# A change to a kernel

A Trainium2 kernel in raw Bass. Each change is traced through the code before it is run; then its result is given, and at the end why.

## The inputs

From the reference program:

~~~python
kernel_name = 'mk_lm_tower_d1_tok_ids1024_r4_3f8f19'
~~~

The reference program's inputs, by name, type and shape:

~~~text
x: int32 [32, 512]
L0_tok_tok_table: float32 [8000, 256]
L0_tok_pos_table: float32 [512, 256]
L0_tok_seg_table: float32 [2, 256]
L0_attn_wq: float32 [256, 256]
L0_attn_wk: float32 [256, 256]
L0_attn_wv: float32 [256, 256]
L0_attn_wgq: float32 [256, 128]
L0_attn_wgk: float32 [256, 128]
L0_attn_wgv: float32 [256, 128]
L0_attn_r_out_w: float32 [128, 256]
L0_attn_gate_local_w: float32 [16, 16]
L0_attn_gate_remote_w: float32 [16, 16]
L0_attn_w_out: float32 [256, 256]
L0_ffn_centroids: float32 [8, 256]
L0_ffn_ln_g: float32 [256]
L0_ffn_ln_b: float32 [256]
L0_ffn_w1: float32 [8, 256, 1024]
L0_ffn_b1: float32 [8, 1024]
L0_ffn_w2: float32 [8, 1024, 256]
L0_ffn_b2: float32 [8, 256]
~~~

## The kernel

This version passes the check below. Parts that the changes do not touch are left out, as marked.

~~~python
from contextlib import ExitStack
import numpy as np
import concourse.bass as bass
from concourse import mybir
from concourse.alu_op_type import AluOpType as ALU
F32 = mybir.dt.float32
BF16 = mybir.dt.bfloat16
I32 = mybir.dt.int32
U32 = mybir.dt.uint32
ACT = mybir.ActivationFunctionType
AX = mybir.AxisListType
P = 128
D = 256
KC = D // P
H = 16
HD = D // H
LH = 8
LD = LH * HD
NL = 64
W = 64
SEP = 102
EPS = 1e-5
NEG = -1e30
G = 4
NU = 5
BITS = 4
RADIX = 1 << BITS
DIGITS = 32 // BITS
TAKEN = -3e38
GT = 4
AHEAD = 3
HB = 4
MB = 3
OW = HD + 1
RW = D + 2
def packed(a):
    bits = (np.ascontiguousarray(a.reshape(P, -1), np.float32).view(np.uint32) >> 16).astype(np.uint16)
    return bits.view(np.float32)
# ... lines 39 to 45 left out
    before = i[:, None] < i[None, :]
# ... lines 47 to 58 left out
    half, tile, lat = np.arange(2), np.arange(tiles), np.arange(NL)
# ... lines 60 to 67 left out
def tower(nc, ins, out, cin, din, widths, SEQS, S, V, F, E):
    TS = S // P
    TOK = SEQS * S
    NT = TOK // P
    C = TOK // E
    CT = C // P
    GR = CT // GT
    FC = F // P
    LC = min(8, NT // 8)
    LT = NT // LC
    assert S // NL * NL == S and TS == 4 and NT <= P and CT == GR * GT
    ctx = ExitStack()
    with ctx:
        attention = ExitStack()
        def sb(name, shape, dt=F32, stack=ctx):
            return stack.enter_context(nc.sbuf_tensor(name, shape, dt))
        def sba(name, shape, dt=F32):
            return sb(name, shape, dt, attention)
        def sem(name):
            return ctx.enter_context(nc.semaphore(name))
        h1_rows = nc.dram_tensor("h1_rows", [TOK, RW], F32, kind="Internal").ap()
        h1_tiles = h1_rows.rearrange("(n p) d -> p n d", p=P)
        banks = ctx.enter_context(nc.psum_tensor("banks", [P, 4, 512], F32))
        S_ps, T_ps = [banks[:, j, :] for j in (0, 1)], [banks[:, j, :] for j in (2, 3)]
        V_ps = ctx.enter_context(nc.psum_tensor("V_ps", [P, 512], F32))
        M_ps = [ctx.enter_context(nc.psum_tensor(f"M_ps{j}", [P, 512], F32)) for j in range(MB)]
# ... lines 94 to 114 left out
        mhalf = sb("mhalf", [P, 1])
# ... lines 116 to 120 left out
        cl = sb("cl", [P, H])
        h1 = sb("h1", [P, 2, RW])
        st1 = sb("st1", [P, 6])
        ve_all = sb("ve_all", [P, NT])
        rs_all = sb("rs_all", [P, NT])
        score = sb("score", [P, E, NT])
        digits = sb("digits", [P, DIGITS, RADIX - 1], I32)
        onesb = sb("onesb", [P, P], BF16)
# ... lines 129 to 154 left out
        idx_cur = sb("idx_cur", [P, CT], I32)
        b1_rows = sb("b1_rows", [E * FC, P])
        b1_all = sb("b1_all", [P, E, FC])
        ve2 = sb("ve2", [P, 2, GT])
        rs2 = sb("rs2", [P, 2, GT])
        r1 = sb("r1", [P, GT])
        nmr = sb("nmr", [P, 2, GT])
        wq = sba("wq", [P, KC, D])
        wk = sba("wk", [P, KC, D])
        wvg = sba("wvg", [P, KC, D + 2 * H + E])
# ... lines 165 to 216 left out
        hrow = sb("hrow", [P, 2, GT, RW])
        y2 = sb("y2", [P, 2, D])
# ... lines 219 to 230 left out
        s_used = sem("s_used")
        s_next = sem("s_next")
        s_cur = sem("s_cur")
        s_gr = [sem(f"s_gr{q}") for q in range(GT)]
        s_var2 = sem("s_var2")
        s_rs2 = sem("s_rs2")
        s_scales = sem("s_scales")
        s_scaled = sem("s_scaled")
        s_y2 = sem("s_y2")
        s_yT = sem("s_yT")
# ... lines 241 to 276 left out
        s_h1out = [sem(f"s_h1out{j}") for j in range(2)]
        s_var1 = sem("s_var1")
        s_rs1 = sem("s_rs1")
        s_std = sem("s_std")
        s_v = sem("s_v")
        def stand(eng):
            eng.sem_inc(s_stand, 1)
        TAKER = {"ET": "A", "RT": "A", "RO": "D", "MT": "A", "WO": "D", "MX": "A",
# ... lines 285 to 297 left out
        MAKE = ("ET", "Q", "K", "G", "PK", "PV", "V")
        TAIL = {"VAL": 6, "RT": 7, "RO": 7, "MT": 8, "WO": 8}
        EMBED_AT, IDX_AT, POOL_AT, NORM_AT = {5: 0, 6: 1, 7: 2, 8: 3}, 4, 2, {6: 0, 7: 1, 8: 2, 9: 3}
        def lag(task):
            name, t = task
            return (TAIL[name] + 2 * t) // len(plan) if name in TAIL else 0
# ... lines 304 to 330 left out
            def here(self, task):
                return task in self.tasks
            def bank(self, task):
                return M_ps[(self.parity + self.tasks.index(task)) % MB]
            def done(self, task):
                if task in self.tasks:
                    return self.n0 + (self.tasks.index(task) + 1)
                return self.n0 - (len(self.prev) - self.prev.index(task) - 1)
            def free(self, eng, task):
                k = self.tasks.index(task) - MB
                if k >= 0:
                    e, count = TAKER[self.tasks[k][0]], self.out(self.tasks[k])
                elif self.prev:
                    e = TAKER[self.prev[k][0]]
                    count = self.before[e] - sum(TAKER[x[0]] == e for x in self.prev[len(self.prev) + k + 1:])
                else:
                    return
                eng.wait_ge(s_mA if e == "A" else s_mD, count)
            def out(self, task, reader=None):
                e = TAKER[task[0]]
                if task in self.tasks and (reader is None or self.tasks.index(task) < self.tasks.index(reader)):
                    k = self.tasks.index(task)
                    return self.before[e] + sum(TAKER[x[0]] == e for x in self.tasks[:k + 1])
                return self.out_before(task)
            def out_before(self, task):
                e = TAKER[task[0]]
                k = self.prev.index(task)
                return self.before[e] - sum(TAKER[x[0]] == e for x in self.prev[k + 1:])
            def end(self, e):
                return self.before[e] + sum(TAKER[x[0]] == e for x in self.tasks)
        LOADS = 20
        block = ctx.enter_context(nc.Block())
        @block.sync
        def _(sp):
# ... lines 365 to 384 left out
            def store(b, q):
                m = Misc(b, q % 2)
                for half in plan:
                    for task in half:
                        name, s = task
                        if name == "MX" and m.here(task):
                            sp.wait_ge(s_mA, m.out(task))
                            for j in range(2):
                                if s == 0:
                                    sp.dma_start(Gq[q % 2][HD * (1 - j)::32, j, :].rearrange("p (t k) -> p t k", t=TS),
                                                 lowl[j::2, :, :]).then_inc(s_low[s], 16)
                                else:
                                    sp.dma_start(Qt[q % 2][HD * (1 - j)::32, j, :, (s - 1) * P:s * P],
                                                 low[(s - 1) % 2][j::2, :, :]).then_inc(s_low[s], 16)
                    for task in half:
                        name, t = task
                        if name == "WO" and m.here(task):
                            sp.wait_ge(s_var1, TS * (b - lag(task)) + t + 1)
                            sp.dma_start(h1_tiles[:, bass.ds(TS * (b - lag(task)) + t, 1), :],
                                         h1[:, t % 2, :].unsqueeze(1)).then_inc(s_h1out[t % 2], 16)
            store(0, 0)
            store(1, 1)
# ... lines 407 to 409 left out
            for b in range(SEQS - 2, SEQS + 1):
                store(b, b % HB)
            sp.wait_ge(s_h1out[0], 16 * (NT // 2 + 1))
            sp.wait_ge(s_h1out[1], 16 * (NT // 2 + 1))
            for t in range(TS):
                sp.wait_ge(s_rows[t], 16 * (SEQS + 1))
            w1_v = ins["w1"].rearrange("e (c p) f -> p e c f", p=P)
            w2_v = ins["w2"].rearrange("e (m p) d -> p e m d", p=P)
            sp.dma_start(w1[:, :, :], w1_v[:, 0, :, :]).then_inc(s_w1, 16)
            sp.dma_start(w2[:, :, :], w2_v[:, 0, :, :]).then_inc(s_w2, 16)
            sp.dma_start(b2[:, :], ins["b2"][0:1, :].to_broadcast([P, D])).then_inc(s_b2, 16)
            with sp.Fori(0, E - 1) as e:
# ... lines 422 to 430 left out
        def pool_gather_rows(pool, n, t):
            if not (isinstance(n, int) and n == 0):
                pool.wait_ge(s_h0, TS * n + t - TS + 1)
            pool.wait_ge(s_idx, n + 1)
            stand(pool)
            nc.gpsimd.indirect_dma_start(
                rows[:, t, :], None, ins["tok_table"],
                bass.IndirectOffsetOnAxis(idx_now[:, t:t + 1], 0)).then_inc(s_rows[t], 16)
        def pool_norm(pool, n, t, hb, m):
            pool.wait_ge(s_var0, TS * n + t + 1)
            nc.gpsimd.tensor_tensor(out=rs0[:, t:t + 1], in0=ve0[:, t:t + 1], in1=mhalf[:, :],
                                    op=ALU.pow).then_inc(s_rs0, 1)
            pool.wait_ge(s_rs0, TS * n + t + 1)
            if m is not None:
                pool.wait_ge(s_misc, m.done(("ET", t)))
            stand(pool)
            nc.gpsimd.tensor_tensor(out=std0[:, hb, t:t + 1], in0=ve0[:, t:t + 1], in1=rs0[:, t:t + 1],
                                    op=ALU.mult).then_inc(s_std, 1)
            nc.gpsimd.tensor_scalar(xn[:, t, :], hres[:, hb, t, :], mv0[:, t, 0:1], rs0[:, t:t + 1],
                                    ALU.subtract, ALU.mult).then_inc(s_xn, 1)
        def pool_gather(pool, gi, q, idx, col):
            pool.wait_ge(s_fin, max(GT * gi, 1) if isinstance(gi, int) else GT * gi)
            stand(pool)
            half = (col // GT) % 2
            nc.gpsimd.indirect_dma_start(
                hrow[:, half, q, :], None, h1_rows,
                bass.IndirectOffsetOnAxis(idx[:, col:col + 1], 0)).then_inc(s_gr[q], 16)
        def pool_expert(pool, e, last):
            for g in range(GR):
                gi = GR * e + g
                if g + 1 < GR:
                    for q in range(GT):
                        pool_gather(pool, gi + 1, q, idx_next if g == 0 else idx_cur, (g + 1) * GT + q)
                elif not last:
                    pool.wait_ge(s_next, e + 2)
                    for q in range(GT):
                        pool_gather(pool, gi + 1, q, idx_next, q)
                if g > 0:
                    pool.wait_ge(s_out[1], 16 * (GT // 2 * gi))
                    pool.sem_inc(s_free, 1)
                if g + 1 < GR:
                    pool_power(pool, gi + 1)
                for q in range(GT):
                    if (g, q) == (0, 0):
                        pool.wait_ge(s_b2, 16 * e + 16)
                        pool.wait_ge(s_cur, e + 1)
                    if (g, q) == (GR - 1, 1) and not last:
                        pool_power(pool, gi + 1)
                    pool.wait_ge(s_fin, GT + GT * gi + q + 1)
                    nc.gpsimd.tensor_tensor(out=orow[:, q % 2, :], in0=orow[:, q % 2, :], in1=b2[:, :],
                                            op=ALU.add).then_inc(s_add, 1)
                    pool.wait_ge(s_add, GT * gi + q + 1)
                    stand(pool)
                    nc.gpsimd.indirect_dma_start(
                        out, bass.IndirectOffsetOnAxis(idx_cur[:, g * GT + q:g * GT + q + 1], 0),
                        orow[:, q % 2, :], None).then_inc(s_out[q % 2], 16)
                    done = ([q - 1] if q else []) + ([q] if (g, q) == (GR - 1, GT - 1) else [])
                    for r in done:
                        pool.wait_ge(s_out[r % 2], 16 * (GT // 2 * gi + r // 2 + 1))
                    if done:
                        pool.sem_inc(s_free, len(done))
        def pool_power(pool, gi):
            pool.wait_ge(s_var2, gi + 1)
            nc.gpsimd.tensor_tensor(out=rs2[:, :, :], in0=ve2[:, :, :],
                                    in1=mhalf[:, :].unsqueeze(2).to_broadcast([P, 2, GT]), op=ALU.pow).then_inc(s_rs2, 1)
        @block.gpsimd
        def _(pool):
            nc.gpsimd.memset(mhalf[:, :], -0.5).then_inc(s_mh, 1)
            pool.wait_ge(s_mh, 1)
            for t in range(TS):
                pool_gather_rows(pool, 0, t)
            for t in range(TS):
                pool_gather_rows(pool, 1, t)
            for t in range(TS):
                pool_norm(pool, 0, t, 0, None)
            for t in range(TS):
                pool_gather_rows(pool, 2, t)
            for t in range(TS):
                pool_norm(pool, 1, t, 1, Misc("head"))
            def sequence(b, q):
                m = Misc(b, q % 2)
                ahead = not isinstance(b, int) or b + 2 < SEQS
                for n, half in enumerate(plan):
                    if ahead and n in EMBED_AT:
                        pool_gather_rows(pool, b + 3, EMBED_AT[n])
                    if ahead and n in NORM_AT:
                        pool_norm(pool, b + 2, NORM_AT[n], (q + 2) % HB, m)
            sequence(0, 0)
            sequence(1, 1)
            with pool.Fori(0, (SEQS - 4) // HB) as i:
                for r in range(HB):
                    sequence(HB * i + 2 + r, (2 + r) % HB)
            for b in range(SEQS - 2, SEQS + 1):
                sequence(b, b % HB)
            pool.wait_ge(s_h1out[0], 16 * (NT // 2 + 1))
            pool.wait_ge(s_h1out[1], 16 * (NT // 2 + 1))
            pool.wait_ge(s_var1, NT)
            nc.gpsimd.tensor_tensor(out=rs_all[:, :], in0=ve_all[:, :], in1=mhalf[:, :].to_broadcast([P, NT]),
                                    op=ALU.pow).then_inc(s_rs1, 1)
            pool.wait_ge(s_next, 1)
            for q in range(GT):
                pool_gather(pool, 0, q, idx_next, q)
            pool_power(pool, 0)
            with pool.Fori(0, E - 1) as e:
                pool_expert(pool, e, False)
            pool_expert(pool, E - 1, True)
            for j in range(2):
                pool.wait_ge(s_out[j], 16 * (NT // 2))
        def act_misc(act, m, task, b, nx):
# ... lines 540 to 579 left out
            elif name == "V":
# ... lines 581 to 584 left out
                nc.scalar.activation(ga[nx][:, t, :], bank[:, D + 2 * H:D + 2 * H + E], ACT.Copy)
                nc.scalar.activation(gt[nx][:, t, :], bank[:, D:D + 2 * H], ACT.Tanh, scale=0.5).then_inc(s_mA, 1)
        def act_exp(act, k, u, pair):
            act.wait_ge(s_ST, 2 * k + pair + 1)
            dst = latT if u == 0 else probT[(u - 1) % 2]
            nc.scalar.activation(dst[:, 2 * pair:2 * pair + 2, :], banks[:, 2 * pair:2 * pair + 2, :],
                                 ACT.Exp).then_inc(s_exp, 1)
        def act_rows(act, gi, q, half):
            if q == 0:
                act.wait_ge(s_scales, gi + 1)
            if q >= 2:
                act.wait_ge(s_yT, GT * gi + q - 1)
            nc.scalar.activation(y2[:, q % 2, :], hrow[:, half, q, 0:D], ACT.Identity, scale=rs2[:, 0, q:q + 1],
                                 bias=nmr[:, 0, q:q + 1]).then_inc(s_y2, 1)
            nc.scalar.activation(hrow[:, half, q, 0:D], hrow[:, half, q, 0:D], ACT.Identity, scale=r1[:, q:q + 1],
                                 bias=nmr[:, 1, q:q + 1]).then_inc(s_scaled, 1)
        def act_group(act, gi, g):
            act_rows(act, gi, 0, g % 2)
            for q in range(GT):
                if q + 1 < GT:
                    act_rows(act, gi, q + 1, g % 2)
                act_transposed(act, gi, q, g)
        def act_transposed(act, gi, q, g):
            act.wait_ge(s_yT, GT * gi + q + 1)
            for c in range(KC):
                ins_ = nc.scalar.activation(hT[g % 2][:, c, q * P:(q + 1) * P], T_ps[q % 2][:, c * P:(c + 1) * P],
                                            ACT.Identity, scale=ln[:, c:c + 1], bias=ln[:, KC + c:KC + c + 1])
            ins_.then_inc(s_hT, 1)
        def act_expert(act, e, last):
            for g in range(GR):
                gi = GR * e + g
                if g == 0:
                    act.wait_ge(s_b1, e + 1)
                for m in range(FC):
                    act.wait_ge(s_l1, FC * gi + m + 1)
                    nc.scalar.activation(hid[:, m, :], S_ps[m % 2][:, 0:GT * P], ACT.Gelu_apprx_tanh,
                                         bias=b1[:, m:m + 1]).then_inc(s_hid, 1)
                if g + 1 < GR or not last:
                    act_group(act, gi + 1, g + 1 if g + 1 < GR else 0)
        @block.scalar
        def _(act):
            act.wait_ge(s_init, 3)
            m = Misc("head")
            for task in head_tasks:
                act_misc(act, m, task, None, 0)
            def sequence(b, q):
                m = Misc(b, q % 2)
                nx = 1 - q % 2
                for s in range(NU):
                    for task in plan[2 * s]:
                        act_misc(act, m, task, b, nx)
                    first, rest = plan[2 * s + 1][0], plan[2 * s + 1][1:]
                    run = m.old if s == 0 else m.new
                    if run:
                        act_exp(act, NU * b + s - 1, (s - 1) % NU, 0)
                    act_misc(act, m, first, b, nx)
                    if run:
                        act_exp(act, NU * b + s - 1, (s - 1) % NU, 1)
                    for task in rest:
                        act_misc(act, m, task, b, nx)
            sequence(0, 0)
            sequence(1, 1)
            with act.Fori(0, (SEQS - 4) // HB) as i:
                for r in range(HB):
                    sequence(HB * i + 2 + r, (2 + r) % HB)
            for b in range(SEQS - 2, SEQS + 1):
                sequence(b, b % HB)
            nc.scalar.activation(scr[:, :], c_ident[:, 0:1], ACT.Copy).then_inc(s_hid, 2)
            act_group(act, 0, 0)
            with act.Fori(0, E - 1) as e:
                act_expert(act, e, False)
            act_expert(act, E - 1, True)
# ... lines 657 to 710 left out
        LPS = M_ps[1][:, 0:2 * CT]
# ... lines 712 to 737 left out
        Q0 = FC
        pe_at = {(2, 1): [("ties", 0)], (2, 3): [("pos", 0)],
                 (2, Q0 + 1): [("list", 0)], (2, Q0 + 2): [("list", 1)], (2, Q0 + 3): [("list", 2)],
                 (3, 0): [("list", 3)], (3, 1): [("list", 4)], (3, 2): [("list", 5)], (3, 3): [("list", 6)],
                 (3, 5): [("list", 7)]}
        dve_at = {(2, 0): [("digit", 7), ("cut", 0)], (2, 2): [("ties", 0)], (2, 4): [("pos", 0)],
                  (2, 5): [("stats", 0)], (2, 6): [("list", 0)], (2, 7): [("scales", 0)], (2, Q0): [("places", 0)],
                  (2, Q0 + 1): [("list", 1)], (2, Q0 + 2): [("list", 2)], (2, Q0 + 3): [("list", 3)],
                  (3, 0): [("list", 4), ("list", 5), ("list", 6), ("list", 7), ("numbers", 0)],
                  (3, Q0 + 1): [("stats", 0)], (3, Q0 + 2): [("scales", 0)]}
        for g in range(2):
            for n, slot in enumerate((2, 5, Q0 + 1, Q0 + 3)):
                pe_at[g, slot] = [("radix", 4 * g + n)]
            dve_at[g, 0] = [("digit", 3)] * g + [("count", 4 * g)]
            dve_at[g, 3] = [("numbers now", 0)] * (g == 0) + [("digit", 4 * g), ("count", 4 * g + 1)]
            dve_at[g, 5] = [("stats", 0)]
            dve_at[g, 6] = [("digit", 4 * g + 1)]
            dve_at[g, 7] = [("scales", 0)]
            dve_at[g, Q0] = [("count", 4 * g + 2)]
            dve_at[g, Q0 + 2] = [("digit", 4 * g + 2), ("count", 4 * g + 3)]
        PE_PARTS = [("radix", k) for k in range(DIGITS)] + [("ties", 0), ("pos", 0)] + [("list", k) for k in range(LC)]
        DVE_PARTS = [(x, k) for k in range(DIGITS) for x in ("count", "digit")] + \
            [(x, 0) for x in ("cut", "ties", "pos", "places")] + [("list", k) for k in range(LC)] + [("numbers", 0)]
        def pe_rows(pe, gi, q):
            pe.wait_ge(s_y2, GT * gi + q + 1)
            if q >= 2:
                pe.wait_ge(s_hT, GT * gi + q - 1)
            else:
                pe.wait_ge(s_hid, 2)
            for c in range(KC):
                mm = nc.tensor.transpose(T_ps[q % 2][:, c * P:(c + 1) * P], y2[:, q % 2, c * P:(c + 1) * P], c_ident)
            mm.then_inc(s_yT, 1)
        def pe_expert(pe, e, last):
            for g in range(GR):
                gi = GR * e + g
# ... lines 773 to 937 left out
            def sequence(b, q):
                par = q % 2
                m = Misc(b, par)
                def half(n):
                    for task in plan[n]:
                        name, t = task
                        if name == "VAL":
                            if m.old if lag(task) else m.new:
                                if lag(task) == 0 and t == 0:
                                    pe.wait_ge(s_mA, m.out_before(("V", TS - 1)))
                                    pe.wait_ge(s_mD, m.out_before(("PV", 0)))
                                values(b - lag(task), (par + lag(task)) % 2, t)
                        else:
                            pe_misc(pe, m, task, b)
                for s in range(NU):
                    if m.new:
                        top_scores(m, b, par, s)
                    half(2 * s)
                    if m.old if s == 0 else m.new:
                        drained = 2 * (NU * b + s + 1) if m.new else 2 * NU * SEQS
                        if s == 0:
                            key_scores(b - 1, 1 - par, NU - 1, drained)
                        else:
                            key_scores(b, par, s - 1, drained)
                    half(2 * s + 1)
# ... lines 963 to 978 left out
        CH = {"n": 0}
        def chain(dve, ins_, base=0):
            CH["n"] += 1
            ins_.then_inc(s_v, 1)
            dve.wait_ge(s_v, base + CH["n"])
        def dve_indices(dve, n):
            for t in range(TS):
                if not (isinstance(n, int) and n == 0):
                    dve.wait_ge(s_rows[t], 16 * n)
            if not (isinstance(n, int) and n == 0):
                nc.vector.tensor_copy(seg_now[:, :].unsqueeze(2), seg_all[:, :, bass.ds(n - 1, 1)])
            nc.vector.tensor_copy(idx_now[:, :].unsqueeze(2), idx_all[:, :, bass.ds(n, 1)]).then_inc(s_idx, 1)
            dve.wait_ge(s_idx, n + 1)
# ... lines 992 to 1004 left out
        def dve_latents(dve, m, base):
            dve.wait_ge(s_mA, m.out(("ET", TS - 1)))
            chain(dve, nc.vector.tensor_reduce(
                xp[:, :, 0, :], x1T[:, :, :].rearrange("p c (n k) -> p c n k", n=NL), AX.X, ALU.add), base)
            nc.vector.tensor_copy(xp[:, :, 1, :], xp[:, :, 0, :]).then_inc(s_xp, 1)
        def dve_tops(dve, k, s):
            for pair in range(2):
                dve.wait_ge(s_S, 2 * k + pair + 1)
                width = H if s == 0 else 2 * G
                tops = mxl[:, pair * H:(pair + 1) * H] if s == 0 else mx[:, s % 2, pair * 2 * G:(pair + 1) * 2 * G]
                nc.vector.tensor_reduce(tops.rearrange("p (g h) -> p g h", g=2),
                                        banks[:, 2 * pair:2 * pair + 2, :].rearrange("p g (h k) -> p g h k", h=width // 2),
                                        AX.X, ALU.max).then_inc(s_max, 1)
        def dve_misc(dve, m, task, b, q, base):
# ... lines 1019 to 1032 left out
            elif name == "RO":
# ... lines 1034 to 1036 left out
                nc.vector.tensor_tensor(mix[:, :].rearrange("p (h d) -> p h d", h=H), loc[:, :, :], r2[:, :, :],
                                        ALU.add).then_inc(s_mix, 1)
            elif name == "WO":
                dve.wait_ge(s_h1out[t % 2], 16 * (TS // 2 * bt + t // 2) + 16)
                dve.wait_ge(s_std, TS * bt + t + 1)
                stand(dve)
                nc.vector.scalar_tensor_tensor(
# ... lines 1044 to 1046 left out
                nc.vector.tensor_tensor(h1[:, t % 2, 0:D], hres[:, (q - lag(task)) % HB, t, :],
                                        bank[:, 0:D], ALU.add).then_inc(s_mD, 1)
                dve.wait_ge(s_mD, m.out(task))
                chain(dve, nc.vector.bn_stats(st1[:, :], h1[:, t % 2, 0:D]), base)
                stand(dve)
                chain(dve, nc.vector.bn_aggr(h1[:, t % 2, D:RW], st1[:, :]), base)
                nc.vector.tensor_scalar(ve_all[:, bass.ds(TS * bt + t, 1)], h1[:, t % 2, D + 1:RW], 1.0 + EPS, EPS * EPS,
                                        ALU.mult, ALU.add).then_inc(s_var1, 1)
        def dve_outputs(dve, b, par, t, base):
            O = V_ps[:, 0:(H + LH) * OW].rearrange("p (h d) -> p h d", d=OW)
            dve.wait_ge(s_PV, TS * b + t + 1)
            nc.vector.tensor_scalar(sg[:, :], gt[par][:, t, :], 0.5, 0.5, ALU.mult, ALU.add)
            chain(dve, nc.vector.reciprocal(rc[:, :].unsqueeze(2), O[:, :, HD:OW]), base)
            nc.vector.tensor_tensor(rem[:, :, :], O[:, H:, 0:HD],
                                    rc[:, H:].unsqueeze(2).to_broadcast([P, LH, HD]), ALU.mult).then_inc(s_rem, 1)
            chain(dve, nc.vector.tensor_tensor(cl[:, :], rc[:, 0:H], sg[:, 0:H], ALU.mult), base)
            nc.vector.tensor_tensor(loc[:, :, :], O[:, 0:H, 0:HD],
                                    cl[:, :].unsqueeze(2).to_broadcast([P, H, HD]), ALU.mult).then_inc(s_O, 1)
        def dve_as_float(dve, src, dst, width, base):
            chain(dve, nc.vector.tensor_scalar(flip[:, 0:width], src, 31, -1 << 31,
                                               ALU.arith_shift_right, ALU.bitwise_or), base)
            chain(dve, nc.vector.scalar_tensor_tensor(out=dst, in0=src, scalar=0x7FFFFFFF, in1=flip[:, 0:width],
                                                      op0=ALU.bitwise_xor, op1=ALU.bitwise_xor), base)
        def dve_choice(dve, n, part, k, base):
# ... lines 1071 to 1091 left out
            elif part == "cut":
                dve_as_float(dve, thr[:, :], cval[:, 0:1], 1, base)
                T_ = cval[:, 0:1].bitcast(F32)
# ... lines 1095 to 1132 left out
            elif part == "numbers":
                dve.wait_ge(s_used, LC * n + LC)
                chain(dve, nc.vector.tensor_copy(rank[:, 0:CT], LPS[:, 0:CT]), base)
                nc.vector.tensor_tensor(idx_next[:, :], rank[:, 0:CT], LPS[:, CT:2 * CT], ALU.add).then_inc(s_next, 1)
        def dve_prefix(dve, base):
            totals = M_ps[0][:, P:P + NT]
            chain(dve, nc.vector.tensor_copy(rank[:, :], totals), base)
            chain(dve, nc.vector.tensor_tensor_scan(cum[:, :], rank[:, :], zeros[:, :], 0.0, ALU.add, ALU.add), base)
            chain(dve, nc.vector.tensor_tensor(cum[:, :], cum[:, :], rank[:, :], ALU.subtract), base)
            chain(dve, nc.vector.tensor_tensor(rank[:, :], cum[:, :], M_ps[0][:, 0:NT], ALU.add), base)
        def dve_stats(dve, gi, half, base):
            if not (isinstance(gi, int) and gi == 0):
                dve.wait_ge(s_scaled, GT * gi)
            for q in range(GT):
                dve.wait_ge(s_gr[q], 16 * gi + 16)
            stand(dve)
            spread = hrow[:, half, :, D + 1:RW]
            nc.vector.tensor_scalar(ve2[:, 0, :].unsqueeze(2), spread, 1.0 + EPS, EPS * EPS, ALU.mult, ALU.add)
            nc.vector.tensor_scalar(ve2[:, 1, :].unsqueeze(2), spread, EPS, None, ALU.add).then_inc(s_var2, 1)
        def dve_scales(dve, gi, half):
            dve.wait_ge(s_rs2, gi + 1)
            stand(dve)
            nc.vector.tensor_scalar(r1[:, :], rs2[:, 1, :], 1.0, None, ALU.add)
            nc.vector.scalar_tensor_tensor(out=nmr[:, :, :],
                                           in0=hrow[:, half, :, D:D + 1].rearrange("p q a -> p a q").to_broadcast([P, 2, GT]),
                                           scalar=-1.0, in1=rs2[:, :, :], op0=ALU.mult, op1=ALU.mult)\
                .then_inc(s_scales, 1)
        def dve_expert(dve, e, last, base):
            dve.wait_ge(s_hid, 2 + FC * GR * e)
            nc.vector.tensor_copy(b1[:, :].unsqueeze(1), b1_all[:, bass.ds(e, 1), :]).then_inc(s_b1, 1)
            for g in range(GR):
                gi = GR * e + g
                more = g + 1 < GR or not last
                def parts(slot):
                    for part, k in dve_at.get((g, slot), []):
                        if part == "stats":
                            if more:
                                dve_stats(dve, gi + 1, (g + 1) % 2, base)
                        elif part == "scales":
                            if more:
                                dve_scales(dve, gi + 1, (g + 1) % 2)
                        elif part == "numbers now":
                            dve.wait_ge(s_free, 2 + CT * e)
                            nc.vector.tensor_copy(idx_cur[:, :], idx_next[:, :]).then_inc(s_cur, 1)
                        elif not last:
                            dve_choice(dve, e + 1, part, k, base)
                for m in range(FC):
                    parts(m)
                for q in range(GT):
                    parts(FC + q)
                    dve.wait_ge(s_l2, GT * gi + q + 1)
                    dve.wait_ge(s_scaled, GT * gi + q + 1)
                    dve.wait_ge(s_free, GT * gi + q + 1)
                    nc.vector.tensor_tensor(orow[:, q % 2, :], O_ps[q % 2][:, 0:D], hrow[:, g % 2, q, 0:D],
                                            ALU.add).then_inc(s_fin, 1)
        @block.vector
        def _(dve):
# ... lines 1190 to 1236 left out
            nc.vector.tensor_tensor(cenT[:, :, :], cenT[:, :, :],
                                    ln[:, 0:KC].unsqueeze(2).to_broadcast([P, KC, E]), ALU.mult).then_inc(s_setE, 2)
            dve.wait_ge(s_setE, 4)
            nc.vector.memset(st0[:, :], 0.0).then_inc(s_O, 1)
            nc.vector.memset(st1[:, :], 0.0).then_inc(s_h1out[0], 16)
            nc.vector.memset(h1[:, :, :], 0.0).then_inc(s_h1out[1], 16)
            m = Misc("head")
            dve_indices(dve, 0)
            dve.wait_ge(s_setT, 3)
# ... lines 1246 to 1261 left out
            def sequence(b, q, base):
                m = Misc(b, q % 2)
                ahead = not isinstance(b, int) or b + 2 < SEQS
                for n, half in enumerate(plan):
                    if m.new and n % 2 == 0:
                        dve_tops(dve, NU * b + n // 2, n // 2)
                    for task in half:
                        name, t = task
                        if name == "VAL" and (m.old if lag(task) else m.new):
                            dve_outputs(dve, b - lag(task), (q + lag(task)) % 2, t, base)
                    if m.make and n == POOL_AT:
                        dve_latents(dve, m, base)
                    if ahead and n == IDX_AT:
                        dve_indices(dve, b + 3)
                    if ahead and n in EMBED_AT:
                        dve_embed(dve, b + 2, EMBED_AT[n], (q + 2) % HB, base)
                    for task in half:
                        dve_misc(dve, m, task, b, q, base)
            sequence(0, 0, 0)
            PER = CH["n"]
            sequence(1, 1, 0)
            PER = CH["n"] - PER
# ... lines 1284 to 1293 left out
            for t in range(TS):
                dve.wait_ge(s_rows[t], 16 * (SEQS + 1))
            dve.wait_ge(s_mD, Misc(SEQS).end("D"))
            dve.wait_ge(s_rs1, 1)
            chain(dve, nc.vector.tensor_tensor(score[:, :, :], score[:, :, :],
                                               rs_all[:, :].unsqueeze(1).to_broadcast([P, E, NT]), ALU.mult), base)
            chain(dve, nc.vector.tensor_tensor(score[:, :, :], score[:, :, :],
                                               kb[:, :].unsqueeze(2).to_broadcast([P, E, NT]), ALU.add), base)
            nc.vector.memset(mx[:, :, :], 0.0).then_inc(s_fin, GT)
            nc.vector.memset(st0[:, :], 0.0).then_inc(s_free, 2)
            for part, k in DVE_PARTS:
                dve_choice(dve, 0, part, k, base)
            dve_stats(dve, 0, 0, base)
            dve_scales(dve, 0, 0)
            base += CH["n"]
            CH["n"] = 0
            PER2 = 6 * DIGITS + 24
# ... lines 1311 to 1316 left out
NAMES = {"x": "x", "tok_table": "L0_tok_tok_table", "pos_table": "L0_tok_pos_table", "seg_table": "L0_tok_seg_table",
# ... lines 1318 to 1322 left out
def kernel(**inputs):
# ... lines 1324 to 1327 left out
    E, _, F = given["w1"].shape
# ... lines 1329 to 1331 left out
    for name, a in given.items():
        arrays[f"in_{name}"] = a
        aps[name] = nc.dram_tensor(f"in_{name}", a.shape, mybir.dt.from_np(a.dtype), kind="ExternalInput").ap()
    out = nc.dram_tensor("out_rows", [seqs * S, D], F32, kind="ExternalOutput").ap()
# ... lines 1336 to 1339 left out
~~~

## The check

Each version is built for the chip and then run in the instruction-level simulator with its race detector on. The run must end, and the outputs must be finite and agree with the reference within bounds. A version can fail by a data race, a semaphore race, a deadlock, NaN or inf, wrong values, a read of memory that it has not written, or a refusal by the build. The simulator fills memory that was never written with NaN and refuses most reads of bytes that still belong to an earlier tile. The race detector takes semaphore waits and drains, with what follows from them, as order. Queue order serves between TensorE's matmuls and transposes, except in the row-tile case below; on another engine it does not order a compute instruction's write after an earlier compute instruction's read, whatever the distance. It also counts as data races, when nothing orders them, two engines on one PSUM bank and 32-partition quadrant, reads included; two matmuls from different row tiles of one tiling mode into one bank and quadrant; and two Pool instructions in which different Q7 cores both read or both write the same 16 partitions, the cores being counted from each operand's start partition. A wait on an engine's compute instruction covers its earlier compute instructions. Most reads of SBUF or PSUM bytes last written under another tensor's name are refused, padding included.

## Change 1, to the kernel above

~~~diff
--- before.py
+++ after.py
@@ -32,7 +32,7 @@
 HB = 4
 MB = 3
 OW = HD + 1
-RW = D + 2
+RW = D + 4
 def packed(a):
     bits = (np.ascontiguousarray(a.reshape(P, -1), np.float32).view(np.uint32) >> 16).astype(np.uint16)
     return bits.view(np.float32)
@@ -121,8 +121,9 @@
         cl = sb("cl", [P, H])
         h1 = sb("h1", [P, 2, RW])
         st1 = sb("st1", [P, 6])
-        ve_all = sb("ve_all", [P, NT])
-        rs_all = sb("rs_all", [P, NT])
+        mv1 = sb("mv1", [P, 2, 2])
+        ve1 = sb("ve1", [P, 2, 2])
+        eps = sb("eps", [P, 2, 2])
         score = sb("score", [P, E, NT])
         digits = sb("digits", [P, DIGITS, RADIX - 1], I32)
         onesb = sb("onesb", [P, P], BF16)
@@ -155,10 +156,6 @@
         idx_cur = sb("idx_cur", [P, CT], I32)
         b1_rows = sb("b1_rows", [E * FC, P])
         b1_all = sb("b1_all", [P, E, FC])
-        ve2 = sb("ve2", [P, 2, GT])
-        rs2 = sb("rs2", [P, 2, GT])
-        r1 = sb("r1", [P, GT])
-        nmr = sb("nmr", [P, 2, GT])
         wq = sba("wq", [P, KC, D])
         wk = sba("wk", [P, KC, D])
         wvg = sba("wvg", [P, KC, D + 2 * H + E])
@@ -232,9 +229,6 @@
         s_next = sem("s_next")
         s_cur = sem("s_cur")
         s_gr = [sem(f"s_gr{q}") for q in range(GT)]
-        s_var2 = sem("s_var2")
-        s_rs2 = sem("s_rs2")
-        s_scales = sem("s_scales")
         s_scaled = sem("s_scaled")
         s_y2 = sem("s_y2")
         s_yT = sem("s_yT")
@@ -277,6 +271,9 @@
         s_h1out = [sem(f"s_h1out{j}") for j in range(2)]
         s_var1 = sem("s_var1")
         s_rs1 = sem("s_rs1")
+        s_nm1 = sem("s_nm1")
+        s_fac = sem("s_fac")
+        s_score = sem("s_score")
         s_std = sem("s_std")
         s_v = sem("s_v")
         def stand(eng):
@@ -399,7 +396,7 @@
                     for task in half:
                         name, t = task
                         if name == "WO" and m.here(task):
-                            sp.wait_ge(s_var1, TS * (b - lag(task)) + t + 1)
+                            sp.wait_ge(s_fac, TS * (b - lag(task)) + t + 1)
                             sp.dma_start(h1_tiles[:, bass.ds(TS * (b - lag(task)) + t, 1), :],
                                          h1[:, t % 2, :].unsqueeze(1)).then_inc(s_h1out[t % 2], 16)
             store(0, 0)
@@ -448,6 +445,21 @@
                                     op=ALU.mult).then_inc(s_std, 1)
             nc.gpsimd.tensor_scalar(xn[:, t, :], hres[:, hb, t, :], mv0[:, t, 0:1], rs0[:, t:t + 1],
                                     ALU.subtract, ALU.mult).then_inc(s_xn, 1)
+        def pool_factors(pool, n, t):
+            own = h1[:, t % 2, :]
+            pool.wait_ge(s_var1, n + t + 1)
+            nc.gpsimd.tensor_tensor(out=own[:, D:D + 2], in0=ve1[:, t % 2, :], in1=mhalf[:, :].to_broadcast([P, 2]),
+                                    op=ALU.pow).then_inc(s_rs1, 1)
+            pool.wait_ge(s_rs1, n + t + 1)
+            stand(pool)
+            nc.gpsimd.tensor_scalar(own[:, D + 2:D + 4], own[:, D:D + 2], mv1[:, t % 2, 0:1], -1.0,
+                                    ALU.mult, ALU.mult).then_inc(s_nm1, 1)
+            new = score[:, :, bass.ds(n + t, 1)]
+            nc.gpsimd.tensor_tensor(out=new, in0=new, in1=own[:, D:D + 1].unsqueeze(1).to_broadcast([P, E, 1]),
+                                    op=ALU.mult).then_inc(s_score, 1)
+            pool.wait_ge(s_nm1, n + t + 1)
+            stand(pool)
+            nc.gpsimd.tensor_scalar(own[:, D + 1:D + 2], own[:, D + 1:D + 2], 1.0, None, ALU.add).then_inc(s_fac, 1)
         def pool_gather(pool, gi, q, idx, col):
             pool.wait_ge(s_fin, max(GT * gi, 1) if isinstance(gi, int) else GT * gi)
             stand(pool)
@@ -468,14 +480,10 @@
                 if g > 0:
                     pool.wait_ge(s_out[1], 16 * (GT // 2 * gi))
                     pool.sem_inc(s_free, 1)
-                if g + 1 < GR:
-                    pool_power(pool, gi + 1)
                 for q in range(GT):
                     if (g, q) == (0, 0):
                         pool.wait_ge(s_b2, 16 * e + 16)
                         pool.wait_ge(s_cur, e + 1)
-                    if (g, q) == (GR - 1, 1) and not last:
-                        pool_power(pool, gi + 1)
                     pool.wait_ge(s_fin, GT + GT * gi + q + 1)
                     nc.gpsimd.tensor_tensor(out=orow[:, q % 2, :], in0=orow[:, q % 2, :], in1=b2[:, :],
                                             op=ALU.add).then_inc(s_add, 1)
@@ -489,10 +497,6 @@
                         pool.wait_ge(s_out[r % 2], 16 * (GT // 2 * gi + r // 2 + 1))
                     if done:
                         pool.sem_inc(s_free, len(done))
-        def pool_power(pool, gi):
-            pool.wait_ge(s_var2, gi + 1)
-            nc.gpsimd.tensor_tensor(out=rs2[:, :, :], in0=ve2[:, :, :],
-                                    in1=mhalf[:, :].unsqueeze(2).to_broadcast([P, 2, GT]), op=ALU.pow).then_inc(s_rs2, 1)
         @block.gpsimd
         def _(pool):
             nc.gpsimd.memset(mhalf[:, :], -0.5).then_inc(s_mh, 1)
@@ -515,6 +519,10 @@
                         pool_gather_rows(pool, b + 3, EMBED_AT[n])
                     if ahead and n in NORM_AT:
                         pool_norm(pool, b + 2, NORM_AT[n], (q + 2) % HB, m)
+                    for task in half:
+                        name, t = task
+                        if name == "WO" and m.here(task):
+                            pool_factors(pool, TS * (b - lag(task)), t)
             sequence(0, 0)
             sequence(1, 1)
             with pool.Fori(0, (SEQS - 4) // HB) as i:
@@ -524,13 +532,9 @@
                 sequence(b, b % HB)
             pool.wait_ge(s_h1out[0], 16 * (NT // 2 + 1))
             pool.wait_ge(s_h1out[1], 16 * (NT // 2 + 1))
-            pool.wait_ge(s_var1, NT)
-            nc.gpsimd.tensor_tensor(out=rs_all[:, :], in0=ve_all[:, :], in1=mhalf[:, :].to_broadcast([P, NT]),
-                                    op=ALU.pow).then_inc(s_rs1, 1)
             pool.wait_ge(s_next, 1)
             for q in range(GT):
                 pool_gather(pool, 0, q, idx_next, q)
-            pool_power(pool, 0)
             with pool.Fori(0, E - 1) as e:
                 pool_expert(pool, e, False)
             pool_expert(pool, E - 1, True)
@@ -590,14 +594,14 @@
             nc.scalar.activation(dst[:, 2 * pair:2 * pair + 2, :], banks[:, 2 * pair:2 * pair + 2, :],
                                  ACT.Exp).then_inc(s_exp, 1)
         def act_rows(act, gi, q, half):
-            if q == 0:
-                act.wait_ge(s_scales, gi + 1)
+            row = hrow[:, half, q, :]
+            act.wait_ge(s_gr[q], 16 * gi + 16)
             if q >= 2:
                 act.wait_ge(s_yT, GT * gi + q - 1)
-            nc.scalar.activation(y2[:, q % 2, :], hrow[:, half, q, 0:D], ACT.Identity, scale=rs2[:, 0, q:q + 1],
-                                 bias=nmr[:, 0, q:q + 1]).then_inc(s_y2, 1)
-            nc.scalar.activation(hrow[:, half, q, 0:D], hrow[:, half, q, 0:D], ACT.Identity, scale=r1[:, q:q + 1],
-                                 bias=nmr[:, 1, q:q + 1]).then_inc(s_scaled, 1)
+            nc.scalar.activation(y2[:, q % 2, :], row[:, 0:D], ACT.Identity, scale=row[:, D:D + 1],
+                                 bias=row[:, D + 2:D + 3]).then_inc(s_y2, 1)
+            nc.scalar.activation(row[:, 0:D], row[:, 0:D], ACT.Identity, scale=row[:, D + 1:D + 2],
+                                 bias=row[:, D + 3:D + 4]).then_inc(s_scaled, 1)
         def act_group(act, gi, g):
             act_rows(act, gi, 0, g % 2)
             for q in range(GT):
@@ -741,18 +745,15 @@
                  (3, 0): [("list", 3)], (3, 1): [("list", 4)], (3, 2): [("list", 5)], (3, 3): [("list", 6)],
                  (3, 5): [("list", 7)]}
         dve_at = {(2, 0): [("digit", 7), ("cut", 0)], (2, 2): [("ties", 0)], (2, 4): [("pos", 0)],
-                  (2, 5): [("stats", 0)], (2, 6): [("list", 0)], (2, 7): [("scales", 0)], (2, Q0): [("places", 0)],
+                  (2, 6): [("list", 0)], (2, Q0): [("places", 0)],
                   (2, Q0 + 1): [("list", 1)], (2, Q0 + 2): [("list", 2)], (2, Q0 + 3): [("list", 3)],
-                  (3, 0): [("list", 4), ("list", 5), ("list", 6), ("list", 7), ("numbers", 0)],
-                  (3, Q0 + 1): [("stats", 0)], (3, Q0 + 2): [("scales", 0)]}
+                  (3, 0): [("list", 4), ("list", 5), ("list", 6), ("list", 7), ("numbers", 0)]}
         for g in range(2):
             for n, slot in enumerate((2, 5, Q0 + 1, Q0 + 3)):
                 pe_at[g, slot] = [("radix", 4 * g + n)]
             dve_at[g, 0] = [("digit", 3)] * g + [("count", 4 * g)]
             dve_at[g, 3] = [("numbers now", 0)] * (g == 0) + [("digit", 4 * g), ("count", 4 * g + 1)]
-            dve_at[g, 5] = [("stats", 0)]
             dve_at[g, 6] = [("digit", 4 * g + 1)]
-            dve_at[g, 7] = [("scales", 0)]
             dve_at[g, Q0] = [("count", 4 * g + 2)]
             dve_at[g, Q0 + 2] = [("digit", 4 * g + 2), ("count", 4 * g + 3)]
         PE_PARTS = [("radix", k) for k in range(DIGITS)] + [("ties", 0), ("pos", 0)] + [("list", k) for k in range(LC)]
@@ -1049,9 +1050,9 @@
                 dve.wait_ge(s_mD, m.out(task))
                 chain(dve, nc.vector.bn_stats(st1[:, :], h1[:, t % 2, 0:D]), base)
                 stand(dve)
-                chain(dve, nc.vector.bn_aggr(h1[:, t % 2, D:RW], st1[:, :]), base)
-                nc.vector.tensor_scalar(ve_all[:, bass.ds(TS * bt + t, 1)], h1[:, t % 2, D + 1:RW], 1.0 + EPS, EPS * EPS,
-                                        ALU.mult, ALU.add).then_inc(s_var1, 1)
+                chain(dve, nc.vector.bn_aggr(mv1[:, t % 2, :], st1[:, :]), base)
+                nc.vector.scalar_tensor_tensor(out=ve1[:, t % 2, :], in0=eps[:, 0, :], scalar=mv1[:, t % 2, 1:2],
+                                               in1=eps[:, 1, :], op0=ALU.mult, op1=ALU.add).then_inc(s_var1, 1)
         def dve_outputs(dve, b, par, t, base):
             O = V_ps[:, 0:(H + LH) * OW].rearrange("p (h d) -> p h d", d=OW)
             dve.wait_ge(s_PV, TS * b + t + 1)
@@ -1140,38 +1141,14 @@
             chain(dve, nc.vector.tensor_tensor_scan(cum[:, :], rank[:, :], zeros[:, :], 0.0, ALU.add, ALU.add), base)
             chain(dve, nc.vector.tensor_tensor(cum[:, :], cum[:, :], rank[:, :], ALU.subtract), base)
             chain(dve, nc.vector.tensor_tensor(rank[:, :], cum[:, :], M_ps[0][:, 0:NT], ALU.add), base)
-        def dve_stats(dve, gi, half, base):
-            if not (isinstance(gi, int) and gi == 0):
-                dve.wait_ge(s_scaled, GT * gi)
-            for q in range(GT):
-                dve.wait_ge(s_gr[q], 16 * gi + 16)
-            stand(dve)
-            spread = hrow[:, half, :, D + 1:RW]
-            nc.vector.tensor_scalar(ve2[:, 0, :].unsqueeze(2), spread, 1.0 + EPS, EPS * EPS, ALU.mult, ALU.add)
-            nc.vector.tensor_scalar(ve2[:, 1, :].unsqueeze(2), spread, EPS, None, ALU.add).then_inc(s_var2, 1)
-        def dve_scales(dve, gi, half):
-            dve.wait_ge(s_rs2, gi + 1)
-            stand(dve)
-            nc.vector.tensor_scalar(r1[:, :], rs2[:, 1, :], 1.0, None, ALU.add)
-            nc.vector.scalar_tensor_tensor(out=nmr[:, :, :],
-                                           in0=hrow[:, half, :, D:D + 1].rearrange("p q a -> p a q").to_broadcast([P, 2, GT]),
-                                           scalar=-1.0, in1=rs2[:, :, :], op0=ALU.mult, op1=ALU.mult)\
-                .then_inc(s_scales, 1)
         def dve_expert(dve, e, last, base):
             dve.wait_ge(s_hid, 2 + FC * GR * e)
             nc.vector.tensor_copy(b1[:, :].unsqueeze(1), b1_all[:, bass.ds(e, 1), :]).then_inc(s_b1, 1)
             for g in range(GR):
                 gi = GR * e + g
-                more = g + 1 < GR or not last
                 def parts(slot):
                     for part, k in dve_at.get((g, slot), []):
-                        if part == "stats":
-                            if more:
-                                dve_stats(dve, gi + 1, (g + 1) % 2, base)
-                        elif part == "scales":
-                            if more:
-                                dve_scales(dve, gi + 1, (g + 1) % 2)
-                        elif part == "numbers now":
+                        if part == "numbers now":
                             dve.wait_ge(s_free, 2 + CT * e)
                             nc.vector.tensor_copy(idx_cur[:, :], idx_next[:, :]).then_inc(s_cur, 1)
                         elif not last:
@@ -1239,7 +1216,10 @@
             dve.wait_ge(s_setE, 4)
             nc.vector.memset(st0[:, :], 0.0).then_inc(s_O, 1)
             nc.vector.memset(st1[:, :], 0.0).then_inc(s_h1out[0], 16)
-            nc.vector.memset(h1[:, :, :], 0.0).then_inc(s_h1out[1], 16)
+            for j in range(2):
+                nc.vector.memset(eps[:, 0, j:j + 1], (1.0 + EPS, 1.0)[j])
+                chain(dve, nc.vector.memset(eps[:, 1, j:j + 1], (EPS * EPS, EPS)[j]))
+            nc.vector.memset(mv1[:, :, :], 0.0).then_inc(s_h1out[1], 16)
             m = Misc("head")
             dve_indices(dve, 0)
             dve.wait_ge(s_setT, 3)
@@ -1294,17 +1274,13 @@
             for t in range(TS):
                 dve.wait_ge(s_rows[t], 16 * (SEQS + 1))
             dve.wait_ge(s_mD, Misc(SEQS).end("D"))
-            dve.wait_ge(s_rs1, 1)
-            chain(dve, nc.vector.tensor_tensor(score[:, :, :], score[:, :, :],
-                                               rs_all[:, :].unsqueeze(1).to_broadcast([P, E, NT]), ALU.mult), base)
+            dve.wait_ge(s_score, NT)
             chain(dve, nc.vector.tensor_tensor(score[:, :, :], score[:, :, :],
                                                kb[:, :].unsqueeze(2).to_broadcast([P, E, NT]), ALU.add), base)
             nc.vector.memset(mx[:, :, :], 0.0).then_inc(s_fin, GT)
             nc.vector.memset(st0[:, :], 0.0).then_inc(s_free, 2)
             for part, k in DVE_PARTS:
                 dve_choice(dve, 0, part, k, base)
-            dve_stats(dve, 0, 0, base)
-            dve_scales(dve, 0, 0)
             base += CH["n"]
             CH["n"] = 0
             PER2 = 6 * DIGITS + 24
~~~

### Trace

1. The hunks, in order.
 - `RW` goes from D + 2 to D + 4 = 260. This widens `h1`, `hrow` and `h1_rows`.
 - `ve_all`, `rs_all` go; `mv1`, `ve1`, `eps`, each [P, 2, 2], arrive.
 - `ve2`, `rs2`, `r1`, `nmr` go.
 - Semaphores `s_var2`, `s_rs2`, `s_scales` go; `s_nm1`, `s_fac`, `s_score` arrive.
 - The SP store of `h1` waits on `s_fac` instead of `s_var1`.
 - `pool_factors` is added on Pool, writing `h1[..., D:D+4]` and one `score` column, and is called in Pool's `sequence`.
 - `pool_power` and its three call sites go, as does the `rs_all` pow.
 - `act_rows` waits on `s_gr[q]` and takes scale and bias from the gathered row.
 - `dve_stats`, `dve_scales` and their slots go; bn_aggr now writes `mv1`, then `ve1`.
 - The memset of `h1` becomes memsets of `eps` and `mv1`; the final `score` multiply goes.

2. Arithmetic. `ve1` = eps[:,0]*var + eps[:,1], with rows (1+EPS, 1) and (EPS², EPS). This gives var*(1+EPS)+EPS² and var+EPS, the two former formulas. The pow with -0.5 fills columns D and D+1. Columns D+2 and D+3 become -mean times these, and then D+1 gains 1.0. ACT computes row*r - mean*r, then row*(1+r2) - mean*r2. The values match the old `rs2`, `nmr`, `r1`.

3. Are the new bytes written before they are read? `h1` columns 0:D come from DVE's add and D:D+4 from Pool, all before `s_fac`, on which the store waits. `eps` is written by memsets whose chain waits cover both. `mv1` is written by bn_aggr before `ve1` reads it. Losing the `h1` memset leaves no unwritten read in the printed lines.

4. Is slot t % 2 of `h1`, `mv1`, `ve1` reused too early? For tile t + 2, DVE waits on `s_h1out[t % 2]`. That store waited for `s_fac` of tile t, the last Pool instruction of that tile, and a wait on it covers the earlier ones. Counts: a memset gives 16, and tile 0 of sequence 0 waits for 16; tile 2 waits for 32, that is one store. Closed.

5. Inside `pool_factors`, the in-place write of D+1 follows a read by the `s_nm1` instruction, and `pool.wait_ge(s_nm1, n + t + 1)` stands between. The read of D:D+2 after the pow has the `s_rs1` wait. The `score` multiply reads only column D, which the last write leaves alone. The `score` column's DVE writer is in lines partly left out (1044 to 1046). The printed fragment puts it before the `s_var1` increment, which Pool awaits. All operands are SBUF, as Pool needs.

6. Could the new Pool waits deadlock? In a half, Pool does its norm and then its factors, while DVE does `dve_embed` and then `dve_misc`. DVE's WO for tile t needs the factors of tile t - 2, which come earlier on Pool, and `s_std`, made a sequence or more ahead. No cycle shows in the printed lines.

7. The tail: DVE waits `s_score` >= NT, after NT calls of `pool_factors`, then adds `kb`. The chain numbering is rebuilt by `base += CH["n"]`, and the removed stats and scales held no chain calls, so PER2 stands.

8. Waits that went with the removed blocks. `dve_stats` waited on `s_gr[q]` at 16*gi + 16 and then incremented `s_var2`. `pool_power` waited on `s_var2` at gi + 1 before Pool went on to later gathers. So no gather of group gi + 1 could be issued until group gi's gathers had landed and a wait had seen them. Does another line now hold this order?

9. First trip. DVE's `memset(mx).then_inc(s_fin, GT)` puts `s_fin` at 4 before the choice parts. After `s_next` reaches 1, Pool runs `pool_gather(pool, 0, q, idx_next, q)` for q = 0..3, each waiting `s_fin` >= 1. Next came `pool_power(pool, 0)`, now gone. `pool_expert` with e = 0, g = 0 immediately calls `pool_gather(pool, gi + 1, q, idx_next, ...)`. Its wait is `s_fin` >= GT*1 = 4, already met by the memset. Nothing between them depends on `s_gr`.

10. So two gathers are in flight on each `s_gr[q]`: group 0 into half 0 and group 1 into half 1, each adding 16. ACT's `act.wait_ge(s_gr[q], 16 * gi + 16)` with gi = 0 waits for 16. The DMA page of the Trainium skill says that engines finish independently, that two DMAs in flight on one semaphore let such a wait pass before the first has landed, and that one semaphore is needed per in-flight slot. Here one `s_gr[q]` serves both halves.

11. Does same-queue issue order close it? The same page states that DMAs through one queue are not ordered in completion and that only the full semaphore increment orders them. Does ACT's consumption hold Pool back? The gathers of group 1 need only `s_fin` = 4, which no ACT work feeds. The question ends in a failure: the wait for 16 can be met by group 1's increments.

12. Middle trip, gi = 5. The gather of group 6 waits for `s_fin` >= 24, meaning groups 0..4 are finished. Whether finishing group 4 already requires ACT to have seen group 5's rows depends on where `pe_rows` stands in `pe_expert`, which is left out. The first trip does not need that answer.

13. Consequence on data: if the wait passes early, ACT's read of `hrow[:, 0, q, :]` is unordered with the DMA writing it. This follows from the ambiguous wait, so the semaphore fault is the primary one.

14. Weighing: the factor arithmetic, slot reuse and deadlock questions closed. The overlap on `s_gr` exists on every schedule, because its only gate is met beforehand. The forecast is a semaphore race at ACT's wait on `s_gr[q]`, with a data race on `hrow` as the lesser alternative label.

Verdict before the run: it fails with a semaphore race (chance of passing: 7 in 100).

### Result

The version failed with a semaphore race.

~~~text
SemaphoreRace: Activation (I-3208) waits for semaphore $112 s_gr0 >= 16, which can be met by Pool (I-1429) (incremented it to 16) and also by Pool (I-1460) (incremented it to 32): on hardware the wait may pass after either.
~~~

## Trying a fix

Steps 9 and 10 found it: Activation (I-3208) is the `act_rows` wait with `gi` = 0 and `q` = 0. Pool I-1429 is group 0's gather, I-1460 group 1's; they make `s_gr0` 16 and 32. Pool must again see one gather land before issuing the next.

~~~diff
--- before.py
+++ after.py
@@ -463,4 +463,6 @@
         def pool_gather(pool, gi, q, idx, col):
             pool.wait_ge(s_fin, max(GT * gi, 1) if isinstance(gi, int) else GT * gi)
+            if not (isinstance(gi, int) and gi == 0):
+                pool.wait_ge(s_gr[q], 16 * gi)
             stand(pool)
             half = (col // GT) % 2
~~~

Before group `gi` is gathered, `s_gr[q]` must hold 16 * `gi`, so each increment follows those that ACT's preceding wait counts. The patch covers all four semaphores and every later trip. The landing needs nothing from the stalled Pool queue, so no cycle arises. `idx_next` and `idx_cur` reuse stays ordered through `s_scaled` and `s_free`. The remaining risk is another race in the new code that this fault hid. Chance of passing: 84 in 100.

The patched version passed the check.

The run confirms that the wait on `s_gr[q]` removes the semaphore race and that the check finds no second fault behind it; the patched version was not run on a chip. The patch cures the fault: a count now stands for one known gather. It gives up the overlap of two gathers with the same `q`, and Pool's later work queues behind that wait. The factors still travel in the gathered row, as the change intended.

## Why change 1 failed

Before the change, `pool_power(pool, 0)` waited on `s_var2`, which `dve_stats` raised only after `s_gr[q]` had reached 16. That kept group 1's gathers behind the count for which `dve_stats` waited, and ACT itself waited on `s_scales`. The change moves the wait on `s_gr[q]` to ACT and leaves nothing that orders Pool's next gathers behind group 0's count.

The skill's DMA page gives the rule: with two DMAs in flight on one semaphore, early engine completions of the second can fill the count. A chip could thus read rows not fully landed; not run.

The trace in hindsight. The forecast was right. Steps 8 to 10 decided it: the removed `s_var2` wait, the `s_fin` gate at 4 met by the memset, and two increments open to one wait. Step 12 left open whether later groups overlap too, because `pe_expert` is partly left out; the message speaks only of the wait for 16. The `hrow` data race of step 13 would follow from the same wait; the message does not report it, and the patched version shows none. In step 14 the words "on every schedule" fit only the missing order: whether the two gathers overlap in time depends on when the first lands. Step 5 leaned on partly omitted lines for the `score` writer, and step 6 claims no cycle in printed lines alone; the patched version's pass bears both out in the simulator.

To carry over. When a change removes or moves code between DMAs that share a semaphore, list the waits that went with it. Then check that each later increment is still ordered after the wait that does not count it, or after the increments that this wait counts; either is enough.
